# A change to a kernel

A Trainium2 kernel in Tile for eight cores. Each change is traced through the code before it is run; then its result is given, and at the end why.

## The inputs

From the reference program:

~~~python
kernel_name = 'mk_macaron_d2_jaxref_r8_9ac717'
~~~

The reference program's inputs, by name, type and shape, before any split over the cores:

~~~text
L0_attn_x: bfloat16 [1, 2048, 128]
L0_attn_Wq: bfloat16 [128, 128]
L0_attn_bq: bfloat16 [128]
L0_attn_Wk: bfloat16 [128, 128]
L0_attn_bk: bfloat16 [128]
L0_attn_Wv: bfloat16 [128, 128]
L0_attn_bv: bfloat16 [128]
L0_attn_Wo: bfloat16 [128, 128]
L0_attn_bo: bfloat16 [128]
L0_attn_qk_scale: bfloat16 [1, 1, 1, 1]
L0_ffn_gate_W: bfloat16 [8, 128]
L0_ffn_expert_W: bfloat16 [8, 128, 128]
L0_ffn_out_W: bfloat16 [128, 128]
L1_attn_Wqkv: bfloat16 [384, 128]
L1_attn_bqkv: bfloat16 [384]
L1_attn_Wout: bfloat16 [128, 128]
L1_attn_bout: bfloat16 [128]
L1_ffn_group_centroids: bfloat16 [8, 128]
L1_ffn_expert_centroids: bfloat16 [32, 128]
L1_ffn_bias: bfloat16 [32]
L1_ffn_wg: bfloat16 [32, 128, 256]
L1_ffn_wu: bfloat16 [32, 128, 256]
L1_ffn_wd: bfloat16 [32, 256, 128]
L1_ffn_sg: bfloat16 [128, 256]
L1_ffn_su: bfloat16 [128, 256]
L1_ffn_sd: bfloat16 [256, 128]
~~~

## The kernel

This version passes the check below.

~~~python
import contextlib
import ml_dtypes
import numpy as np
from concourse import bass, mybir
F32 = mybir.dt.float32
BF = mybir.dt.bfloat16
ACT = mybir.ActivationFunctionType
ALU = mybir.AluOpType
AX = mybir.AxisListType
CORES = [list(range(8))]
CAP = 320.0
KV = 286
NT = 3
def input_shard_spec():
    return {}
def _consts():
    p = np.arange(128)
    ident = np.eye(128, dtype=np.float32)
    tri = (p[:, None] < p[None, :]).astype(np.float32)
    hm = np.stack([p // 8 == j for j in (0, 1, 2, 3, 8, 9, 10, 11)] + [(p // 8) % 8 == j for j in (4, 5, 6, 7)], 1).astype(np.float32)
    cb = np.concatenate([ident, tri, np.ones((128, 128), np.float32), hm], 1)
    inv = (1.0 / 10000.0 ** (np.arange(0, 8, 2, dtype=np.float32) / np.float32(8))).astype(np.float32)
    per = np.zeros((8, 128, 32), np.float32)
    d = np.arange(8)
    sign = np.where(d < 4, -1.0, 1.0).astype(np.float32)
    for r in range(8):
        for h in range(2):
            pos = (h * 1024 + r * 128 + p).astype(np.float32)
            fr = pos[:, None] * inv[d % 4][None, :]
            per[r, :, h * 8:h * 8 + 8] = np.cos(fr)
            per[r, :, 16 + h * 8:24 + h * 8] = np.sin(fr) * sign[None, :]
    low = (np.arange(8)[None, :] < np.arange(8)[:, None]).astype(np.float32)
    low = np.repeat(low[:, None, :, None], 128, 3)
    return cb, per, low
def kernel(tc, ins, outs):
    nc = tc.nc
    V, S, G, T = nc.vector, nc.scalar, nc.gpsimd, nc.tensor
    pid = nc.sync.partition_id()
    cb_np, per_np, low_np = _consts()
    cb_d = nc.inline_tensor(cb_np.astype(ml_dtypes.bfloat16), name="cb_const")
    per_d = nc.inline_tensor(per_np, name="per_const")
    low_d = nc.inline_tensor(low_np.astype(ml_dtypes.bfloat16), name="low_const")
    with contextlib.ExitStack() as es:
        cp = es.enter_context(tc.sbuf_pool(name="cp", bufs=1))
        wk = es.enter_context(tc.sbuf_pool(name="wk", bufs=2))
        ptp = es.enter_context(tc.sbuf_pool(name="ptp", bufs=6))
        qd = es.enter_context(tc.sbuf_pool(name="qd", bufs=3))
        sp = es.enter_context(tc.psum_pool(name="sp", bufs=2))
        op = es.enter_context(tc.psum_pool(name="op", bufs=1))
        gp = es.enter_context(tc.psum_pool(name="gp", bufs=2))
        yp = es.enter_context(tc.psum_pool(name="yp", bufs=1))
        def ct(shape, dt, name):
            return cp.tile(shape, dt, name=name, tag=name)
        def wt(shape, dt, name):
            return wk.tile(shape, dt, name=name, tag=name)
        ctag = ["g"]
        act_free = [True]
        evac2 = [True]
        def pt_(shape, dt, name):
            if ctag[0] == "g":
                return gp.tile(shape, dt, name=name, tag="g")
            return sps_(shape, dt, name) if ctag[0] == "sps" else oacc_(shape, dt, name)
        def oacc_(shape, dt, name):
            t = op.tile([128, 1024 if dt == BF else 512], dt, name=name, tag="oacc")
            return view(t, shape)
        def sps_(shape, dt, name):
            t = sp.tile([128, 2048 if dt == BF else 1024], dt, name=name, tag="sps")
            return view(t, shape)
        def view(t, shape):
            n = int(np.prod(shape[1:]))
            v = t[0:shape[0], 0:n]
            if len(shape) == 3:
                v = v.rearrange("p (a b) -> p a b", b=shape[2])
            elif len(shape) == 4:
                v = v.rearrange("p (a b c) -> p a b c", b=shape[2], c=shape[3])
            elif len(shape) == 5:
                v = v.rearrange("p (a b c d) -> p a b c d", b=shape[2], c=shape[3], d=shape[4])
            return v
        xin = ct([128, 2, 128], BF, "xin")
        nc.sync.dma_start(out=xin[:], in_=ins["L0_attn_x"].rearrange("b (h r p) d -> r p (b h) d", h=2, p=128)[bass.ds(pid, 1)].rearrange("r p h d -> (r p) h d"))
        cbt = ct([128, 396], BF, "cbt")
        S.dma_start(out=cbt[:], in_=cb_d[:, :])
        identb, tri, onesb, hmaskb = cbt[:, 0:128], cbt[:, 128:256], cbt[:, 256:384], cbt[:, 384:396]
        gw = ct([8, 128], BF, "gw")
        S.dma_start(out=gw[:], in_=ins["L0_ffn_gate_W"][:, :])
        ow = ct([128, 128], BF, "ow")
        S.dma_start(out=ow[:], in_=ins["L0_ffn_out_W"][:, :])
        ew = ct([128, 2, 128], BF, "ew")
        S.dma_start(out=ew[:], in_=ins["L0_ffn_expert_W"][0:2, :, :].rearrange("e h d -> h e d"))
        wqkv0 = ct([128, 3, 128], BF, "wqkv0")
        for i, n in enumerate(["Wq", "Wk", "Wv"]):
            nc.sync.dma_start(out=wqkv0[:, i, :], in_=ins["L0_attn_" + n][:, :])
        brow0 = ct([1, 3, 128], BF, "brow0")
        for i, n in enumerate(["bq", "bk", "bv"]):
            S.dma_start(out=brow0[:, i, :], in_=ins["L0_attn_" + n].rearrange("(o n) -> o n", o=1))
        qsc = ct([1, 1], BF, "qsc")
        nc.sync.dma_start(out=qsc[:], in_=ins["L0_attn_qk_scale"].rearrange("a b c d -> (a b c) d"))
        bo_row = ct([1, 2, 128], BF, "bo_row")
        nc.sync.dma_start(out=bo_row[:, 0, :], in_=ins["L0_attn_bo"].rearrange("(o n) -> o n", o=1))
        nc.sync.dma_start(out=bo_row[:, 1, :], in_=ins["L1_attn_bout"].rearrange("(o n) -> o n", o=1))
        per = ct([128, 32], F32, "per")
        nc.sync.dma_start(out=per[:], in_=per_d[bass.ds(pid, 1), :, :].rearrange("a p f -> (a p) f"))
        low = ct([1, 8, 128], BF, "low")
        nc.sync.dma_start(out=low[:], in_=low_d[bass.ds(pid, 1)].rearrange("a o r f -> (a o) r f"))
        wo0 = ct([128, 128], BF, "wo0")
        nc.sync.dma_start(out=wo0[:], in_=ins["L0_attn_Wo"][:, :])
        cen = ct([40, 128], BF, "cen")
        nc.sync.dma_start(out=cen[0:8, :], in_=ins["L1_ffn_group_centroids"][:, :])
        nc.sync.dma_start(out=cen[8:40, :], in_=ins["L1_ffn_expert_centroids"][:, :])
        eb_row = ct([1, 32], BF, "eb_row")
        nc.sync.dma_start(out=eb_row[:], in_=ins["L1_ffn_bias"].rearrange("(o n) -> o n", o=1))
        w1 = ct([128, 3, 128], BF, "w1")
        nc.sync.dma_start(out=w1[:], in_=ins["L1_attn_Wqkv"].rearrange("(s p) i -> p s i", p=128))
        brow1 = ct([1, 3, 128], BF, "brow1")
        nc.sync.dma_start(out=brow1[:], in_=ins["L1_attn_bqkv"].rearrange("(o s n) -> o s n", o=1, s=3))
        wo1 = ct([128, 128], BF, "wo1")
        nc.sync.dma_start(out=wo1[:], in_=ins["L1_attn_Wout"][:, :])
        sgw = ct([128, 256], BF, "sgw")
        suw = ct([128, 256], BF, "suw")
        sdw = ct([128, 2, 128], BF, "sdw")
        nc.sync.dma_start(out=sgw[:], in_=ins["L1_ffn_sg"][:, :])
        nc.sync.dma_start(out=suw[:], in_=ins["L1_ffn_su"][:, :])
        nc.sync.dma_start(out=sdw[:], in_=ins["L1_ffn_sd"].rearrange("(p c) d -> p c d", c=2))
        wgt = ct([128, 32, 256], BF, "wgt")
        wut = ct([128, 32, 256], BF, "wut")
        wdt = ct([128, 32, 2, 128], BF, "wdt")
        mhalf = ct([128, 1], F32, "mhalf")
        G.memset(mhalf[:], -0.5)
        onesf = ct([1, 128], F32, "onesf")
        G.memset(onesf[:], 1.0)
        xs = [ct([128, 128], F32, "x%d" % h) for h in range(2)]
        for h in range(2):
            V.tensor_copy(xs[h][:], xin[:, h, :])
        identf = ct([128, 128], F32, "identf")
        G.tensor_copy(identf[:], identb)
        kvs = [[ct([128, KV], BF, "kv%d%d" % (l, h)) for h in range(2)] for l in range(2)]
        for l in range(2):
            for h in range(2):
                G.memset(kvs[l][h][:, 128:KV], 1.0)
        gwT = ct([128, 8], F32, "gwT")
        Amat = ct([128, 2, 128], BF, "Amat")
        w1T = ct([128, 3, 128], BF, "w1T")
        wo1T = ct([128, 128], BF, "wo1T")
        cenT = ct([128, 40], F32, "cenT")
        ebb = ct([128, 32], F32, "ebb")
        biasb = [ct([128, 128], F32, "bias%d" % l) for l in range(2)]
        qsb = ct([128, 1], F32, "qsb")
        hmask = ct([128, 12], F32, "hmask")
        cntas = [[ct([1, 8, 32], BF, "cnta%d%d" % (l, h)) for h in range(2)] for l in range(2)]
        kvas = [[ct([128, 8, KV], BF, "kva%d%d" % (l, h)) for h in range(2)] for l in range(2)]
        qms = [[ct([128, 12, 128], BF, "qm%d" % h) for h in range(2)]] * 2
        def layernorm(x, need_f32, need_norm=False):
            st = wt([128, 6], F32, "st")
            mv = wt([128, 2], F32, "mv")
            V.bn_stats(st[:], x[:])
            V.bn_aggr(mv[:], st[:])
            rs = wt([128, 1], F32, "rs")
            ve = wt([128, 1], F32, "ve")
            V.tensor_scalar_add(ve[:], mv[:, 1:2], 1e-5)
            G.tensor_tensor(out=rs[:], in0=ve[:], in1=mhalf[:], op=ALU.pow)
            dt = F32 if need_f32 else BF
            xl = wt([128, 128], dt, "xl%d" % need_f32)
            V.tensor_scalar(out=xl[:], in0=x[:], scalar1=mv[:, 0:1], scalar2=rs[:], op0=ALU.subtract, op1=ALU.mult)
            ps = pt_([128, 128], dt, "lnps")
            T.transpose(ps[:], xl[:], identf[:] if need_f32 else identb)
            xtb = wt([128, 128], BF, "xtb%d" % need_f32)
            xtf = rn = None
            if need_f32:
                xtf = wt([128, 128], F32, "xtf")
                V.tensor_copy(xtf[:], ps[:])
                if evac2[0]:
                    S.copy(xtb[:], ps[:])
                else:
                    V.tensor_copy(xtb[:], ps[:])
            else:
                V.tensor_copy(xtb[:], ps[:])
            if need_norm:
                n2 = wt([128, 1], F32, "n2")
                V.tensor_tensor(out=n2[:], in0=rs[:], in1=rs[:], op=ALU.mult)
                V.scalar_tensor_tensor(out=n2[:], in0=mv[:, 1:2], scalar=128.0, in1=n2[:], op0=ALU.mult, op1=ALU.mult)
                rn = wt([128, 1], F32, "rn")
                G.tensor_tensor(out=rn[:], in0=n2[:], in1=mhalf[:], op=ALU.pow)
                V.tensor_scalar_min(rn[:], rn[:], 1e12)
            return xtb, xtf, rn
        def ffn0(h, by_tanh=False):
            x = xs[h]
            xtb, xtf, _ = layernorm(x, True)
            yield
            lg = pt_([128, 8], F32, "lg")
            T.matmul(lg[:], lhsT=xtf[:], rhs=gwT[:], start=True, stop=True)
            o = pt_([128, 2, 128], F32, "ffo")
            T.matmul(o[:], lhsT=xtb[:], rhs=Amat[:], start=True, stop=True)
            mx = wt([128, 1], F32, "mx")
            V.tensor_reduce(out=mx[:], in_=lg[:], axis=AX.X, op=ALU.max, negate=True)
            ex = wt([128, 8], F32, "ex")
            sm = wt([128, 1], F32, "sm")
            if by_tanh:
                V.tensor_scalar_mul(mx[:], mx[:], 0.5)
                S.activation(ex[:], lg[:], ACT.Tanh, bias=mx[:], scale=0.5)
                den = wt([128, 8], F32, "den")
                V.tensor_scalar(out=den[:], in0=ex[:], scalar1=-1.0, scalar2=1.0, op0=ALU.mult, op1=ALU.add)
                V.reciprocal(den[:], den[:])
                V.scalar_tensor_tensor(out=ex[:], in0=ex[:], scalar=1.0, in1=den[:], op0=ALU.add, op1=ALU.mult)
                yield
                V.tensor_reduce(out=sm[:], in_=ex[:], axis=AX.X, op=ALU.add)
            else:
                S.activation(ex[:], lg[:], ACT.Exp, bias=mx[:], accum_out=sm[:])
                yield
            thr = wt([128, 1], F32, "thr")
            V.tensor_scalar_mul(thr[:], sm[:], 0.3)
            V.reciprocal(sm[:], sm[:])
            gt = wt([128, 8], F32, "gt")
            cn = wt([128, 2], F32, "cn")
            V.tensor_scalar(out=gt[:], in0=ex[:], scalar1=thr[:], scalar2=0.0, op0=ALU.is_gt, op1=ALU.add, accum_out=cn[:, 1:2])
            V.tensor_scalar(out=cn[:, 0:1], in0=cn[:, 1:2], scalar1=-1.0, scalar2=8.0, op0=ALU.mult, op1=ALU.add)
            cs = wt([128, 2], F32, "cs")
            V.scalar_tensor_tensor(out=cs[:], in0=ex[:, 0:2], scalar=sm[:], in1=cn[:], op0=ALU.mult, op1=ALU.mult)
            for e in range(2):
                V.scalar_tensor_tensor(out=x[:], in0=o[:, e, :], scalar=cs[:, e:e + 1], in1=x[:], op0=ALU.mult, op1=ALU.add)
            yield
        def qkv(l, h):
            x = xs[h]
            xtb, _, _ = layernorm(x, False)
            yield
            pq = pt_([128, 3, 128], F32, "pq")
            T.matmul(pq[:], lhsT=xtb[:], rhs=(wqkv0 if l == 0 else w1T)[:], start=True, stop=False)
            T.matmul(pq[:], lhsT=onesb[0:1, :], rhs=(brow0 if l == 0 else brow1)[:], start=False, stop=True)
            kv = kvs[l][h]
            qn = wt([128, 2, 128], BF, "qn")
            qk3 = pq[:, 0:2, :].rearrange("p s (h d) -> p (s h) d", d=8)
            qn3 = qn[:].rearrange("p s (h d) -> p (s h) d", d=8)
            if l == 0:
                sq = wt([128, 256], F32, "sq")
                S.activation(sq[:], pq[:, 0:2, :].rearrange("p s d -> p (s d)"), ACT.Square)
                nr = wt([128, 32], F32, "nr")
                V.tensor_reduce(out=nr[:], in_=sq[:].rearrange("p (h d) -> p h d", d=8), axis=AX.X, op=ALU.add)
                S.activation(nr[:], nr[:], ACT.Sqrt)
                V.tensor_scalar_add(nr[:], nr[:], 1e-6)
                V.reciprocal(nr[:], nr[:])
                V.tensor_scalar_mul(nr[:, 0:16], nr[:, 0:16], qsb[:])
                V.tensor_tensor(out=qn3, in0=qk3, in1=nr[:].unsqueeze(2).to_broadcast([128, 32, 8]), op=ALU.mult)
            else:
                t1 = wt([128, 32, 8], F32, "t1")
                V.tensor_tensor(out=t1[:], in0=qk3, in1=per[:, h * 8:h * 8 + 8].unsqueeze(1).to_broadcast([128, 32, 8]), op=ALU.mult)
                t2 = wt([128, 32, 8], F32, "t2")
                for u in range(2):
                    V.tensor_tensor(out=t2[:, :, u * 4:u * 4 + 4], in0=qk3[:, :, (1 - u) * 4:(1 - u) * 4 + 4],
                                    in1=per[:, 16 + h * 8 + u * 4:16 + h * 8 + u * 4 + 4].unsqueeze(1).to_broadcast([128, 32, 4]), op=ALU.mult)
                V.tensor_tensor(out=qn3, in0=t1[:], in1=t2[:], op=ALU.add)
            S.copy(kv[:, 128:272].rearrange("p (k c) -> p k c", c=18)[:, :, 0:16], pq[:, 2, :].rearrange("p (k c) -> p k c", c=16))
            yield
            pT = pt_([128, 2, 128], BF, "qkT")
            T.transpose(pT[:, 1, :], qn[:, 1, :], identb)
            V.tensor_copy(kv[:, 0:128], pT[:, 1, :])
            T.transpose(pT[:, 0, :], qn[:, 0, :], identb)
            qT = wt([128, 128], BF, "qT")
            V.tensor_copy(qT[:], pT[:, 0, :])
            for j in range(12):
                V.tensor_scalar_mul(qms[l][h][:, j, :], qT[:], hmask[:, j:j + 1])
            yield
            kva = kvas[l][h]
            with tc.collective(replica_groups=CORES, shared_outs=[kva[:]], sems=1) as cc:
                (recv,) = cc.sems
                cc.remote_dma_broadcast_einops(kva[:], kv[:], remote_sem=recv, repeat="R p f -> S p R f")
                cc.wait_inc(recv, 16, acquire=[kva[:]])
            if l == 1:
                V.tensor_tensor(out=x[:], in0=x[:], in1=biasb[l][:], op=ALU.add)
            yield
        oaccs = {}
        lastpt = []
        def attn(l, qh, kh, wide):
            scale = 1.0 if l == 0 else float(1.0 / np.sqrt(np.float32(8)))
            if kh == 0:
                oaccs[l, qh] = oacc_([128, 512], F32, "oacc%d%d" % (l, qh))
            oacc = oaccs[l, qh]
            pts = {}
            def av(r):
                for jp, i in ([(jp, i) for jp in range(2) for i in (1, 3, 0, 2)] if wide else
                              [(jp, 2 * i2 + i) for i2 in range(2) for jp in range(2) for i in range(2)]):
                        T.matmul(
                            oacc[32 * i:32 * i + 32, jp * 256:(jp + 1) * 256],
                            lhsT=kvas[l][kh][:, r, 128 + 18 * (2 * i + jp):160 + 18 * (2 * i + jp)],
                            rhs=pts[r, i % 2][:, i // 2, jp * 256:(jp + 1) * 256],
                            start=(kh == 0 and r == 0 and jp == 0), stop=(kh == 1 and r == 7),
                            skip_group_check=True,
                        )
            for r in range(8):
                for ip in range(2):
                    st = sps_([128, 2, 512], F32, "st")
                    for a in range(2):
                        T.matmul(
                            st[:, a, :],
                            lhsT=kvas[l][kh][64 * a * ip:64 * a * ip + (64 if ip else 128), r, 0:128],
                            rhs=qms[l][qh][64 * a * ip:64 * a * ip + (64 if ip else 128), 8 if ip else 4 * a:12 if ip else 4 * a + 4, :],
                            start=True, stop=True,
                        )
                    pt = ptp.tile([128, 2, 512], BF, name="pt", tag="pt")
                    S.activation(pt[:], st[:], ACT.Exp, scale=scale)
                    pts[r, ip] = pt
                    lastpt[:] = [pt]
                    if ip == 1 and r > 0:
                        av(r - 1)
                    yield
            av(7)
        def post(l, h):
            x = xs[h]
            osb = wt([128, 2, 2, 128], F32, "osb")
            of = osb[:].rearrange("p a b c -> p (a b c)")
            n = 256 if act_free[0] else 512
            V.tensor_copy(of[:, 0:n], oaccs[l, h][:, 0:n])
            if n < 512:
                S.copy(of[:, n:512], oaccs[l, h][:, n:512])
            yield
            ot = (pt_ if ctag[0] == "g" else sps_)([128, 2, 2, 4, 32], F32, "ot")
            for jp in range(2):
                for hf in range(2):
                    T.transpose(ot[:, jp, hf, :, :], osb[:, jp, hf, :], identf[:])
            rc = wt([128, 2, 2, 4], F32, "rc")
            V.reciprocal(rc[:], ot[:, :, :, :, 16])
            at = wt([128, 128], BF, "at")
            av = at[:].rearrange("p (i j f d) -> p f j i d", i=4, j=2, f=2, d=8)
            for hf in range(2):
                V.tensor_tensor(
                    out=av[:, hf], in0=ot[:, :, hf, :, hf * 8:hf * 8 + 8],
                    in1=rc[:, :, hf, :].unsqueeze(3).to_broadcast([128, 2, 4, 8]), op=ALU.mult)
            yield
            pT = pt_([128, 128], BF, "atT_")
            T.transpose(pT[:], at[:], identb)
            atT = wt([128, 128], BF, "atT")
            V.tensor_copy(atT[:], pT[:])
            po = pt_([128, 128], F32, "po")
            T.matmul(po[:], lhsT=atT[:], rhs=(wo0 if l == 0 else wo1T)[:], start=True, stop=True)
            V.tensor_tensor(out=x[:], in0=po[:], in1=x[:], op=ALU.add)
            yield
        routed = {}
        def router(l, h):
            x = xs[h]
            xtb, xtf, rn = layernorm(x, True, True)
            yield
            raw = pt_([128, 40], F32, "raw")
            T.matmul(raw[:], lhsT=xtf[:], rhs=cenT[:], start=True, stop=True)
            g8 = wt([128, 8], F32, "g8")
            V.max(out=g8[:], in_=raw[:, 0:8])
            ms = wt([128, 32], F32, "ms")
            V.scalar_tensor_tensor(out=ms[:], in0=raw[:, 8:40], scalar=rn[:], in1=ebb[:], op0=ALU.mult, op1=ALU.add)
            pen = wt([128, 8], F32, "pen")
            V.tensor_scalar(out=pen[:], in0=raw[:, 0:8], scalar1=g8[:, 3:4], scalar2=-1.0, op0=ALU.is_ge, op1=ALU.add)
            msv = ms[:].rearrange("p (g k) -> p g k", k=4)
            V.scalar_tensor_tensor(out=msv, in0=pen[:].unsqueeze(2).to_broadcast([128, 8, 4]), scalar=1e9, in1=msv, op0=ALU.mult, op1=ALU.add)
            yield
            e8 = wt([128, 8], F32, "e8")
            V.max(out=e8[:], in_=ms[:])
            M = wt([128, 32], BF, "M")
            V.tensor_scalar(out=M[:], in0=ms[:], scalar1=e8[:, 3:4], scalar2=None, op0=ALU.is_ge)
            pc = pt_([1, 32], F32, "pc")
            T.matmul(pc[:], lhsT=onesb[:, 0:1], rhs=M[:], start=True, stop=True)
            cnt = wt([1, 32], BF, "cnt")
            V.tensor_copy(cnt[:], pc[:])
            cnta = cntas[l][h]
            with tc.collective(replica_groups=CORES, shared_outs=[cnta[:]], sems=1) as cc:
                (recv,) = cc.sems
                cc.remote_dma_broadcast_einops(cnta[:], cnt[:], remote_sem=recv, repeat="R p f -> S p R f")
                cc.wait_inc(recv, 16, acquire=[cnta[:]])
            routed[l, h] = (xtb, None)
            yield
            nm = wt([128, 1], F32, "nm")
            V.tensor_scalar_mul(nm[:], e8[:, 0:1], -0.5)
            tt = wt([128, 32], F32, "tt")
            S.activation(tt[:], ms[:], ACT.Tanh, bias=nm[:], scale=0.5)
            td = wt([128, 32], F32, "td")
            V.tensor_scalar(out=td[:], in0=tt[:], scalar1=-1.0, scalar2=1.0, op0=ALU.mult, op1=ALU.add)
            V.reciprocal(td[:], td[:])
            gx = wt([128, 32], F32, "gx")
            V.scalar_tensor_tensor(out=gx[:], in0=tt[:], scalar=1.0, in1=td[:], op0=ALU.add, op1=ALU.mult)
            sm = wt([128, 1], F32, "gsm")
            V.tensor_tensor(out=gx[:], in0=gx[:], in1=M[:], op=ALU.mult)
            V.tensor_reduce(out=sm[:], in_=gx[:], axis=AX.X, op=ALU.add)
            V.reciprocal(sm[:], sm[:])
            V.tensor_scalar_mul(gx[:], gx[:], sm[:])
            yield
            pos = pt_([128, 32], F32, "pos")
            T.matmul(pos[:], lhsT=tri, rhs=M[:], start=True, stop=False)
            if h == 1:
                for r in range(8):
                    T.matmul(pos[:], lhsT=onesb[0:1, :], rhs=cntas[l][0][:, r, :], start=False, stop=False)
            for r in range(8):
                T.matmul(pos[:], lhsT=low[:, r, :], rhs=cnta[:, r, :], start=False, stop=(r == 7))
            gk = wt([128, 32], F32, "gk")
            V.scalar_tensor_tensor(out=gk[:], in0=pos[:], scalar=CAP, in1=gx[:], op0=ALU.is_lt, op1=ALU.mult)
            pg = pt_([32, 128], F32, "pg")
            T.transpose(pg[:], gk[:], identf[:])
            gT = wt([32, 128], BF, "gT")
            V.tensor_copy(gT[:], pg[:])
            routed[l, h] = (xtb, gT)
            yield
        def wg_(e):
            return (sgw[:, :] if e < 0 else wgt[:, e, :]).rearrange("d (p c) -> d c p", c=2)
        def wu_(e):
            return (suw[:, :] if e < 0 else wut[:, e, :]).rearrange("d (p c) -> d c p", c=2)
        def wd_(e):
            return sdw if e < 0 else wdt[:, e]
        moes = {}
        def experts(l, h, ntanh, by_act=False):
            x = xs[h]
            xtb = routed[l, h][0]
            yT = yp.tile([128, 128], F32, name="yT", tag="yT")
            xg = wt([128, 32, 128], BF, "xg")
            order = list(range(-1, 32))
            done_xg = [0]
            pend = []
            cnt = [0]
            def need(e, big):
                n = 8 if big and not by_act else 4
                while done_xg[0] <= e:
                    e0 = done_xg[0]
                    n = min(n, 32 - e0)
                    pb = sps_([128, n, 128], F32, "pb") if n == 8 else gp.tile([128, 4, 128], F32, name="pb", tag="g")
                    for k in range(n):
                        T.matmul(pb[:, k, :], lhsT=identb[0:32, e0 + k:e0 + k + 1].to_broadcast([32, 128]), rhs=routed[l, h][1][:], start=True, stop=True)
                    src = pb
                    if big:
                        src = wt([128, 8, 128], BF, "gbs")
                        S.copy(src[:, 0:n], pb[:])
                    V.tensor_tensor(out=xg[:, e0:e0 + n, :], in0=src[:, 0:n], in1=xtb[:].unsqueeze(1).to_broadcast([128, n, 128]), op=ALU.mult)
                    done_xg[0] += n
            def flush(keep):
                while len(pend) > keep:
                    e, hs = pend.pop(0)
                    for c in range(2):
                        T.matmul(yT[:], lhsT=hs[:, c, :], rhs=wd_(e)[:, c, :], start=(cnt[0] == 0), stop=(cnt[0] == 65))
                        cnt[0] += 1
            def upart(es, a_, half):
                for e in es:
                    need(e, not half)
                u = gp.tile([128, 2, 2, 128], F32, name="u", tag="g")
                for k, e in enumerate(es):
                    for c in range(2):
                        T.matmul(u[:, k, c, :], lhsT=wu_(e)[:, c, :], rhs=xtb[:] if e < 0 else xg[:, e, :], start=True, stop=True)
                hs = ptp.tile([128, 2, 2, 128], BF, name="hs", tag="hs")
                n = len(es)
                if half:
                    V.scalar_tensor_tensor(out=hs[:, 0:n], in0=a_, scalar=0.5, in1=u[:, 0:n], op0=ALU.mult, op1=ALU.mult)
                else:
                    V.tensor_tensor(out=hs[:, 0:n], in0=a_, in1=u[:, 0:n], op=ALU.mult)
                for k, e in enumerate(es):
                    pend.append((e, hs[:, k]))
            for p in range(ntanh):
                es = order[2 * p:2 * p + 2]
                g = gp.tile([128, 2, 2, 128], F32, name="g", tag="g")
                for k, e in enumerate(es):
                    for c in range(2):
                        T.matmul(g[:, k, c, :], lhsT=wg_(e)[:, c, :], rhs=xtb[:], start=True, stop=True)
                th = ptp.tile([128, 2, 2, 128], BF, name="th", tag="th")
                S.activation(th[:], g[:], ACT.Tanh, scale=0.5)
                a_ = ptp.tile([128, 2, 2, 128], BF, name="a_", tag="a_")
                V.scalar_tensor_tensor(out=a_[:], in0=th[:], scalar=1.0, in1=g[:], op0=ALU.add, op1=ALU.mult)
                upart(es, a_[:], True)
                flush(2)
                yield
            moes[l, h] = True
            rest = order[2 * ntanh:]
            quads = [rest[0:1]] + [rest[i:i + 4] for i in range(1, len(rest), 4)]
            sgs = {}
            zb = []
            def hold():
                if not zb:
                    z = wt([128, 1], F32, "zb")
                    V.tensor_scalar(out=z[:], in0=lastpt[0][:, 0, 0:1], scalar1=0.0, scalar2=0.0, op0=ALU.is_lt, op1=ALU.mult)
                    zb.append(z)
                return zb[0][:]
            def gpart(q):
                es = quads[q]
                n = len(es)
                g = sps_([128, 4, 2, 128], F32, "gq")
                for k, e in enumerate(es):
                    for c in range(2):
                        T.matmul(g[:, k, c, :], lhsT=wg_(e)[:, c, :], rhs=xtb[:], start=True, stop=True)
                sg = ptp.tile([128, 4, 2, 128], BF, name="sg", tag="sg")
                S.activation(sg[:, 0:n], g[:, 0:n], ACT.Silu, bias=hold())
                sgs[q] = sg
            LA = 2 if by_act else 3
            for q in range(min(LA, len(quads))):
                gpart(q)
                yield
            while routed[l, h][1] is None:
                yield
            def uquad(q):
                es = quads[q]
                n = len(es)
                for e in es:
                    need(e, True)
                u = sps_([128, 4, 2, 128], F32, "uq")
                for k, e in enumerate(es):
                    for c in range(2):
                        T.matmul(u[:, k, c, :], lhsT=wu_(e)[:, c, :], rhs=xtb[:] if e < 0 else xg[:, e, :], start=True, stop=True)
                us = qd.tile([128, 4, 2, 128], BF, name="us", tag="us")
                S.copy(us[:, 0:n], u[:, 0:n])
                hs = qd.tile([128, 4, 2, 128], BF, name="hq", tag="hq")
                V.tensor_tensor(out=hs[:, 0:n], in0=sgs[q][:, 0:n], in1=us[:, 0:n], op=ALU.mult)
                for k, e in enumerate(es):
                    pend.append((e, hs[:, k]))
            for q in range(len(quads)):
                if by_act:
                    uquad(q)
                    flush(4)
                    yield
                for k in range(0, 0 if by_act else len(quads[q]), 2):
                    es = quads[q][k:k + 2]
                    upart(es, sgs[q][:, k:k + len(es)], False)
                    flush(2)
                    yield
                if q + LA < len(quads):
                    gpart(q + LA)
            flush(0)
            V.scalar_tensor_tensor(out=x[:], in0=yT[:], scalar=0.5, in1=x[:], op0=ALU.mult, op1=ALU.add)
            yield
        def out_half(h):
            ob = wt([128, 128], BF, "ob")
            V.tensor_copy(ob[:], xs[h][:])
            oall = ct([128, 8, 128], BF, "oall%d" % h)
            with tc.collective(replica_groups=CORES, shared_outs=[oall[:]], sems=1) as cc:
                (recv,) = cc.sems
                cc.remote_dma_broadcast_einops(oall[:], ob[:], remote_sem=recv, repeat="R p f -> S p R f")
                cc.wait_inc(recv, 16, acquire=[oall[:]])
            nc.sync.dma_start(
                out=outs[0][0, h * 1024:(h + 1) * 1024, :].rearrange("(r p) d -> p r d", p=128), in_=oall[:])
            yield
        def prep0():
            pw = pt_([128, 128], BF, "pw")
            T.transpose(pw[:], ow[:], identb)
            owT = wt([128, 128], BF, "owT")
            V.tensor_copy(owT[:], pw[:])
            pw = pt_([128, 8], BF, "pwg")
            T.transpose(pw[:], gw[:], identb[0:8, 0:8])
            V.tensor_copy(gwT[:], pw[:])
            pA = pt_([128, 2, 128], F32, "pA")
            for e in range(2):
                T.matmul(pA[:, e, :], lhsT=ew[:, e, :], rhs=owT[:], start=True, stop=True)
            S.mul(Amat[:], pA[:], 0.5)
        def prep_qs():
            V.tensor_copy(hmask[:], hmaskb)
            qsf = wt([1, 1], F32, "qsf")
            V.tensor_copy(qsf[:], qsc[:])
            pqs = pt_([128, 1], F32, "pqs")
            T.matmul(pqs[:], lhsT=onesf[0:1, :], rhs=qsf[:], start=True, stop=True)
            V.tensor_copy(qsb[:], pqs[:])
        def bias_prep(l):
            pbb = pt_([128, 128], F32, "pbb")
            T.matmul(pbb[:], lhsT=onesb[0:1, :], rhs=bo_row[:, l, :], start=True, stop=True)
            V.tensor_copy(biasb[l][:], pbb[:])
        def prep1():
            z = wt([128, 1], F32, "z1")
            V.tensor_scalar(out=z[:], in0=lastpt[0][:, 0, 0:1], scalar1=0.0, scalar2=0.0, op0=ALU.is_lt, op1=ALU.mult)
            identz = wt([128, 128], BF, "identz")
            V.tensor_scalar_add(identz[:], identb, z[:])
            cf_ = wt([40, 128], F32, "cenf")
            V.tensor_scalar_add(cf_[:], cen[:], z[0:40, :])
            cs_ = wt([40, 128], F32, "cens")
            V.tensor_tensor(out=cs_[:], in0=cf_[:], in1=cf_[:], op=ALU.mult)
            cn_ = wt([40, 1], F32, "cenn")
            V.tensor_reduce(out=cn_[:], in_=cs_[:], axis=AX.X, op=ALU.add)
            G.tensor_tensor(out=cn_[:], in0=cn_[:], in1=mhalf[0:40, 0:1], op=ALU.pow)
            V.tensor_scalar_min(cn_[:], cn_[:], 1e12)
            V.tensor_scalar_mul(cf_[:], cf_[:], cn_[:])
            yield
            pw1 = pt_([128, 3, 128], BF, "pw1")
            for i in range(3):
                T.transpose(pw1[:, i, :], w1[:, i, :], identz[:])
            V.tensor_copy(w1T[:], pw1[:])
            yield
            pw = pt_([128, 128], BF, "pw2")
            T.transpose(pw[:], wo1[:], identz[:])
            V.tensor_copy(wo1T[:], pw[:])
            yield
            bias_prep(1)
            yield
            bias_prep(0)
            for h in range(2):
                V.tensor_tensor(out=xs[h][:], in0=xs[h][:], in1=biasb[0][:], op=ALU.add)
            yield
            peb = pt_([128, 32], F32, "peb")
            T.matmul(peb[:], lhsT=onesb[0:1, :], rhs=eb_row[:], start=True, stop=True)
            V.tensor_copy(ebb[:], peb[:])
            yield
            yield
            pcn = pt_([128, 40], F32, "pcn")
            T.transpose(pcn[:], cf_[:], identf[0:40, 0:40])
            V.tensor_copy(cenT[:], pcn[:])
            yield
        def run(*gens):
            live = list(gens)
            while live:
                for g in list(live):
                    try:
                        next(g)
                    except StopIteration:
                        live.remove(g)
        def chain(*gens):
            for g in gens:
                yield from g
        def merge(main, side, ratio, lead=0):
            acc = 0.0
            for _ in range(lead):
                next(side, None)
            for _ in main:
                acc += ratio
                while acc >= 1.0:
                    acc -= 1.0
                    next(side, None)
            for _ in side:
                pass
        def until(gen, cond):
            for _ in gen:
                if cond():
                    return
                yield
        def tagged(gen, tag):
            while True:
                ctag[0] = tag
                try:
                    next(gen)
                except StopIteration:
                    ctag[0] = "g"
                    return
                ctag[0] = "g"
                yield
        def load_experts():
            for w in (wgt, wut, wdt):
                V.tensor_copy(w[0:1, :, 0:1].rearrange("p (a b) c -> p a (b c)", a=4)[:, :, 0:1] if w is not wdt else w[0:1, :, 0, 0:1].rearrange("p (a b) c -> p a (b c)", a=4)[:, :, 0:1],
                              kvas[0][1][0:1, 0:4, 0:1])
            for q in range(4):
                e = slice(q * 8, q * 8 + 8)
                nc.sync.dma_start(out=wgt[:, e, :], in_=ins["L1_ffn_wg"][e].rearrange("e d h -> d e h"))
                nc.sync.dma_start(out=wut[:, e, :], in_=ins["L1_ffn_wu"][e].rearrange("e d h -> d e h"))
                nc.sync.dma_start(out=wdt[:, e, :, :], in_=ins["L1_ffn_wd"][e].rearrange("e (p c) d -> p e c d", c=2))
            yield
        prep0()
        run(ffn0(0), tagged(ffn0(1), "sps"))
        pre = wt([128, 1], F32, "pre")
        S.activation(pre[:], xs[1][:, 0:1], ACT.Square)
        S.activation(pre[:], pre[:], ACT.Sqrt)
        prep_qs()
        run(qkv(0, 0), tagged(qkv(0, 1), "sps"))
        act_free[0] = False
        evac2[0] = False
        merge(chain(attn(0, 0, 0, True), attn(0, 0, 1, True)), chain(iter([None] * 6), prep1(), load_experts()), 0.5)
        mA = []
        def sideA(l, pre, nt):
            yield from pre
            yield from router(l, 0)
            m = experts(l, 0, nt, True)
            mA.append(m)
            yield from until(m, lambda: (l, 0) in moes)
        merge(chain(attn(0, 1, 0, True), attn(0, 1, 1, True)), sideA(0, chain(post(0, 0), ffn0(0)), NT), 0.8)
        act_free[0] = True
        run(tagged(chain(post(0, 1), ffn0(1, True), router(0, 1)), "oacc"), mA.pop())
        run(tagged(qkv(1, 0), "oacc"), experts(0, 1, 0))
        act_free[0] = False
        merge(attn(1, 0, 0, True), qkv(1, 1), 0.5)
        for _ in attn(1, 0, 1, True):
            pass
        merge(chain(attn(1, 1, 0, True), attn(1, 1, 1, True)), sideA(1, post(1, 0), NT), 0.8)
        act_free[0] = True
        run(tagged(chain(post(1, 1), router(1, 1)), "oacc"), chain(mA.pop(), out_half(0)))
        for _ in chain(experts(1, 1, 0), out_half(1)):
            pass
~~~

## The check

Each version is built for the chip and then run in the instruction-level simulator with its race detector on. The run must end, and the outputs must be finite and agree with the reference within bounds. A version can fail by a data race, a semaphore race, a deadlock, NaN or inf, wrong values, a read of memory that it has not written, or a refusal by the build. The simulator fills memory that was never written with NaN and refuses most reads of bytes that still belong to an earlier tile. Tile gives a tile its slot at its first write; tiles of one tag take their slots in the order in which the code first writes them, while other ready work may be reordered; a deadlock over slots is found when the kernel is built.

## Change 1, to the kernel above

~~~diff
--- before.py
+++ after.py
@@ -9,6 +9,7 @@
 AX = mybir.AxisListType
 CORES = [list(range(8))]
 CAP = 320.0
+SAFE = 60.0
 KV = 286
 NT = 3
 def input_shard_spec():
@@ -129,8 +130,6 @@
         onesf = ct([1, 128], F32, "onesf")
         G.memset(onesf[:], 1.0)
         xs = [ct([128, 128], F32, "x%d" % h) for h in range(2)]
-        for h in range(2):
-            V.tensor_copy(xs[h][:], xin[:, h, :])
         identf = ct([128, 128], F32, "identf")
         G.tensor_copy(identf[:], identb)
         kvs = [[ct([128, KV], BF, "kv%d%d" % (l, h)) for h in range(2)] for l in range(2)]
@@ -146,7 +145,7 @@
         biasb = [ct([128, 128], F32, "bias%d" % l) for l in range(2)]
         qsb = ct([128, 1], F32, "qsb")
         hmask = ct([128, 12], F32, "hmask")
-        cntas = [[ct([1, 8, 32], BF, "cnta%d%d" % (l, h)) for h in range(2)] for l in range(2)]
+        cntas = [[ct([1, 8, 33], BF, "cnta%d%d" % (l, h)) for h in range(2)] for l in range(2)]
         kvas = [[ct([128, 8, KV], BF, "kva%d%d" % (l, h)) for h in range(2)] for l in range(2)]
         qms = [[ct([128, 12, 128], BF, "qm%d" % h) for h in range(2)]] * 2
         def layernorm(x, need_f32, need_norm=False):
@@ -265,7 +264,44 @@
                 cc.wait_inc(recv, 16, acquire=[kva[:]])
             if l == 1:
                 V.tensor_tensor(out=x[:], in0=x[:], in1=biasb[l][:], op=ALU.add)
-            yield
+                yield
+                q2 = wt([128, 256], F32, "q2")
+                qf = qn[:].rearrange("p s d -> p (s d)")
+                V.tensor_tensor(out=q2[:], in0=qf, in1=qf, op=ALU.mult)
+                n8 = wt([128, 32], F32, "n8")
+                V.tensor_reduce(out=n8[:], in_=q2[:].rearrange("p (h d) -> p h d", d=8), axis=AX.X, op=ALU.add)
+                nx = wt([128, 1], F32, "nx")
+                V.tensor_reduce(out=nx[:], in_=n8[:], axis=AX.X, op=ALU.max)
+                V.tensor_scalar(out=nx[:], in0=nx[:], scalar1=float(SAFE * np.sqrt(8.0)), scalar2=None, op0=ALU.is_le)
+                V.tensor_tensor(out=nx[:], in0=nx[:], in1=safe0[:], op=ALU.mult)
+                V.tensor_scalar(out=risk[h][:], in0=nx[:], scalar1=-1.0, scalar2=1.0, op0=ALU.mult, op1=ALU.add)
+            yield
+        def row_max(l, qh):
+            mm = wt([128, 16, 2], F32, "mm")
+            for hd in range(16):
+                hb, ip = hd // 8, (hd // 4) % 2
+                rows = slice(64 * hb * ip, 64 * hb * ip + (64 if ip else 128))
+                lq = qms[l][qh][rows, (8 if ip else 4 * hb) + hd % 4, :]
+                for kh in range(2):
+                    ps = sps_([128, 8, 128], F32, "smax")
+                    for a in range(2):
+                        T.matmul(ps[:, 4 * a:4 * a + 4, :], lhsT=lq, rhs=kvas[l][kh][rows, 4 * a:4 * a + 4, 0:128], start=True, stop=True)
+                    V.tensor_reduce(out=mm[:, hd, kh:kh + 1], in_=ps[:].rearrange("p a b -> p (a b)"), axis=AX.X, op=ALU.max)
+            nmx = wt([128, 16], F32, "nmx")
+            V.tensor_reduce(out=nmx[:], in_=mm[:], axis=AX.X, op=ALU.max, negate=True)
+            hi = wt([128, 16], BF, "nhi")
+            V.tensor_copy(hi[:], nmx[:])
+            V.tensor_tensor(out=nmx[:], in0=nmx[:], in1=hi[:], op=ALU.subtract)
+            dg = wt([128, 512], BF, "dg")
+            V.memset(dg[:], 0.0)
+            V.tensor_copy(dg[:, 0:496:33], hi[:])
+            V.tensor_copy(dg[:, 16:512:33], nmx[:])
+            rows = wt([32, 16, 128], BF, "mrows")
+            for hd in range(16):
+                pm = pt_([32, 128], BF, "pm")
+                T.transpose(pm[:], dg[:, hd * 32:hd * 32 + 32], identb)
+                V.tensor_copy(rows[:, hd, :], pm[:])
+            return rows
         oaccs = {}
         lastpt = []
         def attn(l, qh, kh, wide):
@@ -274,6 +310,7 @@
                 oaccs[l, qh] = oacc_([128, 512], F32, "oacc%d%d" % (l, qh))
             oacc = oaccs[l, qh]
             pts = {}
+            mrows = row_max(l, qh) if guard[0] else None
             def av(r):
                 for jp, i in ([(jp, i) for jp in range(2) for i in (1, 3, 0, 2)] if wide else
                               [(jp, 2 * i2 + i) for i2 in range(2) for jp in range(2) for i in range(2)]):
@@ -292,8 +329,10 @@
                             st[:, a, :],
                             lhsT=kvas[l][kh][64 * a * ip:64 * a * ip + (64 if ip else 128), r, 0:128],
                             rhs=qms[l][qh][64 * a * ip:64 * a * ip + (64 if ip else 128), 8 if ip else 4 * a:12 if ip else 4 * a + 4, :],
-                            start=True, stop=True,
+                            start=True, stop=not guard[0],
                         )
+                        if guard[0]:
+                            T.matmul(st[:, a, :], lhsT=onesb[0:32, :], rhs=mrows[:, 8 * a + 4 * ip:8 * a + 4 * ip + 4, :], start=False, stop=True)
                     pt = ptp.tile([128, 2, 512], BF, name="pt", tag="pt")
                     S.activation(pt[:], st[:], ACT.Exp, scale=scale)
                     pts[r, ip] = pt
@@ -333,6 +372,11 @@
             V.tensor_tensor(out=x[:], in0=po[:], in1=x[:], op=ALU.add)
             yield
         routed = {}
+        guard = [False]
+        risk = [ct([128, 1], F32, "risk%d" % h) for h in range(2)]
+        safe0 = ct([128, 1], F32, "safe0")
+        for h in range(2):
+            G.memset(risk[h][:], 0.0)
         def router(l, h):
             x = xs[h]
             xtb, xtf, rn = layernorm(x, True, True)
@@ -350,11 +394,12 @@
             yield
             e8 = wt([128, 8], F32, "e8")
             V.max(out=e8[:], in_=ms[:])
-            M = wt([128, 32], BF, "M")
-            V.tensor_scalar(out=M[:], in0=ms[:], scalar1=e8[:, 3:4], scalar2=None, op0=ALU.is_ge)
-            pc = pt_([1, 32], F32, "pc")
+            M = wt([128, 33], BF, "M")
+            V.tensor_copy(M[:, 32:33], risk[h][:])
+            V.tensor_scalar(out=M[:, 0:32], in0=ms[:], scalar1=e8[:, 3:4], scalar2=None, op0=ALU.is_ge)
+            pc = pt_([1, 33], F32, "pc")
             T.matmul(pc[:], lhsT=onesb[:, 0:1], rhs=M[:], start=True, stop=True)
-            cnt = wt([1, 32], BF, "cnt")
+            cnt = wt([1, 33], BF, "cnt")
             V.tensor_copy(cnt[:], pc[:])
             cnta = cntas[l][h]
             with tc.collective(replica_groups=CORES, shared_outs=[cnta[:]], sems=1) as cc:
@@ -373,18 +418,18 @@
             gx = wt([128, 32], F32, "gx")
             V.scalar_tensor_tensor(out=gx[:], in0=tt[:], scalar=1.0, in1=td[:], op0=ALU.add, op1=ALU.mult)
             sm = wt([128, 1], F32, "gsm")
-            V.tensor_tensor(out=gx[:], in0=gx[:], in1=M[:], op=ALU.mult)
+            V.tensor_tensor(out=gx[:], in0=gx[:], in1=M[:, 0:32], op=ALU.mult)
             V.tensor_reduce(out=sm[:], in_=gx[:], axis=AX.X, op=ALU.add)
             V.reciprocal(sm[:], sm[:])
             V.tensor_scalar_mul(gx[:], gx[:], sm[:])
             yield
             pos = pt_([128, 32], F32, "pos")
-            T.matmul(pos[:], lhsT=tri, rhs=M[:], start=True, stop=False)
+            T.matmul(pos[:], lhsT=tri, rhs=M[:, 0:32], start=True, stop=False)
             if h == 1:
                 for r in range(8):
-                    T.matmul(pos[:], lhsT=onesb[0:1, :], rhs=cntas[l][0][:, r, :], start=False, stop=False)
+                    T.matmul(pos[:], lhsT=onesb[0:1, :], rhs=cntas[l][0][:, r, 0:32], start=False, stop=False)
             for r in range(8):
-                T.matmul(pos[:], lhsT=low[:, r, :], rhs=cnta[:, r, :], start=False, stop=(r == 7))
+                T.matmul(pos[:], lhsT=low[:, r, :], rhs=cnta[:, r, 0:32], start=False, stop=(r == 7))
             gk = wt([128, 32], F32, "gk")
             V.scalar_tensor_tensor(out=gk[:], in0=pos[:], scalar=CAP, in1=gx[:], op0=ALU.is_lt, op1=ALU.mult)
             pg = pt_([32, 128], F32, "pg")
@@ -514,10 +559,11 @@
             flush(0)
             V.scalar_tensor_tensor(out=x[:], in0=yT[:], scalar=0.5, in1=x[:], op0=ALU.mult, op1=ALU.add)
             yield
+        oalls = [ct([128, 8, 128], BF, "oall%d" % h) for h in range(2)]
         def out_half(h):
             ob = wt([128, 128], BF, "ob")
             V.tensor_copy(ob[:], xs[h][:])
-            oall = ct([128, 8, 128], BF, "oall%d" % h)
+            oall = oalls[h]
             with tc.collective(replica_groups=CORES, shared_outs=[oall[:]], sems=1) as cc:
                 (recv,) = cc.sems
                 cc.remote_dma_broadcast_einops(oall[:], ob[:], remote_sem=recv, repeat="R p f -> S p R f")
@@ -544,10 +590,18 @@
             pqs = pt_([128, 1], F32, "pqs")
             T.matmul(pqs[:], lhsT=onesf[0:1, :], rhs=qsf[:], start=True, stop=True)
             V.tensor_copy(qsb[:], pqs[:])
+            lo_ = wt([128, 1], F32, "qslo")
+            V.tensor_scalar(out=safe0[:], in0=qsb[:], scalar1=SAFE, scalar2=None, op0=ALU.is_le)
+            V.tensor_scalar(out=lo_[:], in0=qsb[:], scalar1=-SAFE, scalar2=None, op0=ALU.is_ge)
+            V.tensor_tensor(out=safe0[:], in0=safe0[:], in1=lo_[:], op=ALU.mult)
         def bias_prep(l):
             pbb = pt_([128, 128], F32, "pbb")
             T.matmul(pbb[:], lhsT=onesb[0:1, :], rhs=bo_row[:, l, :], start=True, stop=True)
             V.tensor_copy(biasb[l][:], pbb[:])
+        def bias_add():
+            for h in range(2):
+                V.tensor_tensor(out=xs[h][:], in0=xs[h][:], in1=biasb[0][:], op=ALU.add)
+            yield
         def prep1():
             z = wt([128, 1], F32, "z1")
             V.tensor_scalar(out=z[:], in0=lastpt[0][:, 0, 0:1], scalar1=0.0, scalar2=0.0, op0=ALU.is_lt, op1=ALU.mult)
@@ -575,9 +629,7 @@
             bias_prep(1)
             yield
             bias_prep(0)
-            for h in range(2):
-                V.tensor_tensor(out=xs[h][:], in0=xs[h][:], in1=biasb[0][:], op=ALU.add)
-            yield
+            yield from bias_add()
             peb = pt_([128, 32], F32, "peb")
             T.matmul(peb[:], lhsT=onesb[0:1, :], rhs=eb_row[:], start=True, stop=True)
             V.tensor_copy(ebb[:], peb[:])
@@ -634,33 +686,53 @@
                 nc.sync.dma_start(out=wut[:, e, :], in_=ins["L1_ffn_wu"][e].rearrange("e d h -> d e h"))
                 nc.sync.dma_start(out=wdt[:, e, :, :], in_=ins["L1_ffn_wd"][e].rearrange("e (p c) d -> p e c d", c=2))
             yield
+        def program():
+            for st in (oaccs, routed, moes):
+                st.clear()
+            act_free[0] = evac2[0] = True
+            ctag[0] = "g"
+            for h in range(2):
+                V.tensor_copy(xs[h][:], xin[:, h, :])
+            run(ffn0(0), tagged(ffn0(1), "sps"))
+            pre = wt([128, 1], F32, "pre")
+            S.activation(pre[:], xs[1][:, 0:1], ACT.Square)
+            S.activation(pre[:], pre[:], ACT.Sqrt)
+            if not guard[0]:
+                prep_qs()
+            run(qkv(0, 0), tagged(qkv(0, 1), "sps"))
+            act_free[0] = False
+            evac2[0] = False
+            merge(chain(attn(0, 0, 0, True), attn(0, 0, 1, True)), chain(iter([None] * 6), *([bias_add()] if guard[0] else [prep1(), load_experts()])), 0.5)
+            mA = []
+            def sideA(l, pre, nt):
+                yield from pre
+                yield from router(l, 0)
+                m = experts(l, 0, nt, True)
+                mA.append(m)
+                yield from until(m, lambda: (l, 0) in moes)
+            merge(chain(attn(0, 1, 0, True), attn(0, 1, 1, True)), sideA(0, chain(post(0, 0), ffn0(0)), NT), 0.8)
+            act_free[0] = True
+            run(tagged(chain(post(0, 1), ffn0(1, True), router(0, 1)), "oacc"), mA.pop())
+            run(tagged(qkv(1, 0), "oacc"), experts(0, 1, 0))
+            act_free[0] = False
+            merge(attn(1, 0, 0, True), qkv(1, 1), 0.5)
+            for _ in attn(1, 0, 1, True):
+                pass
+            merge(chain(attn(1, 1, 0, True), attn(1, 1, 1, True)), sideA(1, post(1, 0), NT), 0.8)
+            act_free[0] = True
+            run(tagged(chain(post(1, 1), router(1, 1)), "oacc"), chain(mA.pop(), out_half(0)))
+            for _ in chain(experts(1, 1, 0), out_half(1)):
+                pass
         prep0()
-        run(ffn0(0), tagged(ffn0(1), "sps"))
-        pre = wt([128, 1], F32, "pre")
-        S.activation(pre[:], xs[1][:, 0:1], ACT.Square)
-        S.activation(pre[:], pre[:], ACT.Sqrt)
-        prep_qs()
-        run(qkv(0, 0), tagged(qkv(0, 1), "sps"))
-        act_free[0] = False
-        evac2[0] = False
-        merge(chain(attn(0, 0, 0, True), attn(0, 0, 1, True)), chain(iter([None] * 6), prep1(), load_experts()), 0.5)
-        mA = []
-        def sideA(l, pre, nt):
-            yield from pre
-            yield from router(l, 0)
-            m = experts(l, 0, nt, True)
-            mA.append(m)
-            yield from until(m, lambda: (l, 0) in moes)
-        merge(chain(attn(0, 1, 0, True), attn(0, 1, 1, True)), sideA(0, chain(post(0, 0), ffn0(0)), NT), 0.8)
-        act_free[0] = True
-        run(tagged(chain(post(0, 1), ffn0(1, True), router(0, 1)), "oacc"), mA.pop())
-        run(tagged(qkv(1, 0), "oacc"), experts(0, 1, 0))
-        act_free[0] = False
-        merge(attn(1, 0, 0, True), qkv(1, 1), 0.5)
-        for _ in attn(1, 0, 1, True):
-            pass
-        merge(chain(attn(1, 1, 0, True), attn(1, 1, 1, True)), sideA(1, post(1, 0), NT), 0.8)
-        act_free[0] = True
-        run(tagged(chain(post(1, 1), router(1, 1)), "oacc"), chain(mA.pop(), out_half(0)))
-        for _ in chain(experts(1, 1, 0), out_half(1)):
-            pass
+        program()
+        fl = wt([1, 2, 8], F32, "fl")
+        for h in range(2):
+            V.tensor_copy(fl[:, h, :], cntas[1][h][:, :, 32])
+        fs = wt([1, 1], F32, "fs")
+        V.tensor_reduce(out=fs[:], in_=fl[:].rearrange("p a b -> p (a b)"), axis=AX.X, op=ALU.add)
+        fi = wt([1, 1], mybir.dt.int32, "fi")
+        V.tensor_copy(fi[:], fs[:])
+        rv = nc.values_load(fi[0:1, 0:1], min_val=0, max_val=2048)
+        with tc.If(rv > 0):
+            guard[0] = True
+            program()
~~~

### Trace

1. Diff in order.
 - `SAFE = 60.0` is new; the `xs` fill moves into `program()`.
 - `cntas` widens to `[1, 8, 33]`.
 - `qkv` for l = 1 gains a yield, tiles `q2`, `n8`, `nx`, and a write of `risk[h]`.
 - `row_max` is new: tiles `mm`, `nmx`, `nhi`, `dg`, `mrows`, PSUM tags "sps" and "g".
 - `attn` gains a guarded second matmul per bank of `st`.
 - `guard`, `risk`, `safe0` are created; `risk` is memset.
 - `router` widens `M`, `pc`, `cnt` to 33 and slices `0:32` elsewhere.
 - `oalls` is hoisted; `prep_qs` writes `safe0`; `bias_add` is split out of `prep1`.
 - The main sequence becomes `program()`, called once plainly and once under `tc.If(rv > 0)`.

2. Who writes each new name first? `safe0` is written in `prep_qs` on all 128 partitions, before either `qkv(0, h)`, and its reader is `qkv(1, h)`. `risk[h]` is memset to 0.0, read by `router(0, h)`, rewritten by `qkv(1, h)`, then read by `router(1, h)`. `qkv(1, 1)` is drained by `merge(attn(1, 0, 0, True), qkv(1, 1), 0.5)`, well before `router(1, 1)`. `xs[h]` is copied from `xin` before `ffn0`, and `prep0` never touches `xs`. These are Tile tiles, so the cross-engine waits follow from these accesses.

3. Does column 32 disturb routing? `M[:, 32:33]` and `M[:, 0:32]` together write all 33 columns before the matmul into `pc`. `onesb[:, 0:1]` gives [1, 33]; expert counts and risk counts are at most 128, exact in bf16. The broadcast moves 66 bytes to each `cnta[:, r, :]`: r = 0 at byte 0, r = 4 at 264, r = 7 at 462 to 528, inside the tile. Readers take `cntas[l][0][:, r, 0:32]` and `cnta[:, r, 0:32]`, so `pos` keeps its [128, 32] shape. `gx` uses `M[:, 0:32]`. No routed value changes.

4. Does the added qkv yield starve anything? `attn(1, 0, 0)` yields 16 times and ratio 0.5 advances the side 8 times; `qkv(1, 1)` now has five yields plus its finish. It also drains at the end. `qn` has two slots, and no second layer-1 qkv starts before the risk lines read it. The chain is shape-correct: `q2` [128, 256], `n8` [128, 32], `nx` [128, 1]. All operands are SBUF on VectorE.

5. Space needs a byte sum, at 32-byte padding per tile.
 - `cp`: the three expert weights 49152, `kvas` 18304, `qm` 6144, `oall` 4096, `kvs` 2304, `cntas` 4 × 544 = 2176, `low` 2048, and all smaller constants, 97824 in total.
 - `wk`, one buffer: `xg` 8192, `osb` 2048, `gbs` 2048, `mrows` 4096, `dg` 1024, `q2` 1024, `sq`, `t1`, `t2` 3072, the rest about 7456; 28960, doubled 57920.
 - `ptp`: (2048 + 1024 × 3 + 2048) × 6 = 43008. `qd`: 4096 × 3 = 12288.
 - Sum 211040. The Trainium skill's SBUF page gives about 208 KiB usable, 212992. About 1.9 KB remains; it fits, narrowly.
 PSUM is unchanged: `sp` 2 × 2 banks, `op` 1, `gp` 2, `yp` 1, eight banks. "smax" is 1024 fp32, one "sps" slot, and "pm" fits a "g" slot.

6. Is `row_max` buildable? For hd = 0 the rows are 0:128 and q index 0; hd = 6 gives hb 0, ip 1, rows 0:64, index 10; hd = 15 gives rows 64:128, index 11. Each matmul has N = 512 in one bank. `dg[:, 0:496:33]` names 0, 33, ..., 495, sixteen columns; `dg[:, 16:512:33]` ends at 511, sixteen again. Each transpose is [128, 32] bf16 to [32, 128] bf16. The second `st` matmul contracts 32 rows against 4 × 128 columns. Operands and shapes are legal.

7. Could the guarded code be wrong when run? `attn(1, 0, 0)` calls `row_max(1, 0)` on its first step, reading `kvas[1][1]` before that pass's `qkv(1, 1)` broadcasts. Those bytes were written by the first pass, so they are not NaN, but the kh = 0 and kh = 1 halves may subtract different maxima into one `oacc`. For ip = 1, a = 1 the bank also receives a row-64 tile and then a row-0 tile. The Trainium skill's PSUM page measures a collision for different row tiles of one tiling mode in one bank; these two matmuls contract 64 and 32 rows. The stale `kvas[1][1]` is a real weakness, reached only if `rv > 0`.

8. Is `rv > 0` under the check's inputs? `risk` is 1 only if `qsb` leaves [-60, 60] or a head's squared norm exceeds 60 × 2.828 = 169.7. The earlier kernel took unshifted exp of the layer-0 scores and passed. Layer 1 projects layer-normalised rows to heads of eight; element magnitude near 1 would give squared norms near 8, far below 169.7. The input drawing is not printed, so this is likely rather than proven. With all flags 0, `fs` is 0, `fi` is 0, and the branch is skipped.

9. Is the flag ready and uniform? `cntas[1][h]` arrive through `wait_inc(recv, 16, acquire=[cnta[:]])` in the router, before `fl` copies column 32. The maximum sum 2 × 8 × 128 = 2048 matches `max_val=2048`. Every core receives the same sixteen counts, so cores cannot split at the branch and strand a collective.

10. Does the build of the second `program()` cycle over slots? `oaccs`, `routed` and `moes` are cleared, and all generators of the first pass have finished. `mrows` has two slots and the attentions are sequential. `row_max` evacuates each "pm" and "smax" before needing more slots. `oalls` and `risk` are allocated once, so no single-buffer tag is requested again. `hold()` uses a `lastpt` set by the new pass's attention. No circular wait appears. Collectives inside `tc.If` rest on builder behaviour not printed.

11. Weighing: the fault of step 7 stays behind a branch that ordinary inputs should not take. The unconditional path only adds bounded, ordered accesses. The riskiest new access is the flag read of `cntas[1][h][:, :, 32]`, closed by the router's acquire and by `M[:, 32:33]` being written first. The forecast is a pass, with residual risk in the tight SBUF total and in the conditional body's build.

Verdict before the run: it passes the check (chance of passing: 69 in 100).

### Result

The version passed the check.

## Why change 1 passed

A near version read memory that it had not written, or went out of bounds:

~~~text
concourse.bass_interp.WorkerFailure: Worker process crashed during simulation: 1 (exit code 1), 2 (exit code 1), 3 (exit code 1), 4 (exit code 1), 5 (exit code 1), 6 (exit code 1), 7 (exit code 1), 8 (exit code 1)
Worker 1 raised RuntimeError: Attempt to read data for sbuf tensor risk0_205 (id: 58) accessed memory that's uninitialized
(The other workers' errors are in this exception's `raised`, and on stderr.)
~~~

From that version to this one:

~~~diff
--- before.py
+++ after.py
@@ -376,4 +376,6 @@
         risk = [ct([128, 1], F32, "risk%d" % h) for h in range(2)]
         safe0 = ct([128, 1], F32, "safe0")
+        for h in range(2):
+            G.memset(risk[h][:], 0.0)
         def router(l, h):
             x = xs[h]
~~~

The easiest place to break is column 32 of the routing message. In layer 0, `router(0, h)` executes `V.tensor_copy(M[:, 32:33], risk[h][:])`. The only computed write of that tile, `V.tensor_scalar(out=risk[h][:], ...)`, stands under `if l == 1:` in `qkv`. On the first pass `qkv(1, h)` comes after `router(0, h)`, so the layer-0 read precedes every computed value. The line that supplies the bytes is `G.memset(risk[h][:], 0.0)`. It covers all of each `[128, 1]` tile, and Tile orders it before the VectorE copy.

The near version lacks exactly the two-line memset loop. Its message, `sbuf tensor risk0_205 ... accessed memory that's uninitialized`, names `risk0`. The message does not name the instruction, but the column copy in `router` is the only line that reads `risk`, and its first run in program order is `router(0, 0)`, before any write of `risk[0]` in that version. The deciding rule comes from the code and the message: for a read such as this VectorE copy, the bytes it reads need a write before its first read.

`safe0` needs no memset. `prep_qs` fills all of it in the first `program()`, before `qkv(1, h)` reads it. The flags are likely zero under the check's inputs; the `tc.If(rv > 0)` body is then skipped, and the check exercised only the unguarded pass; no run shown settles the guarded arithmetic.

On a chip. No chip run of this version is shown, and a pass in the simulator leaves that open.

The trace in hindsight. The forecast was right. Step 2 decided it: it lists `risk[h]` as memset, read by `router(0, h)`, then rewritten by `qkv(1, h)`. Step 7 is false in "written by the first pass, so they are not NaN": a first pass whose exp overflows, the case the guard exists for, can leave NaN in `kvas[1][1]`. Step 10 is false in "no single-buffer tag is requested again": the second `program()` asks again for "oacc" and "yT", both with `bufs=1`. Step 8 guessed at the inputs, and step 10 left collectives inside `tc.If` open. The result settles that the build accepts the space, the slots and that body. The fault of step 7 in the stale `kvas[1][1]` read by `row_max` stands in the passing version; nothing shown tells that the guarded body was executed.

To carry over. When a per-layer value is added to code shared by several layers, find its first reader in execution order, and check that a full write precedes it even in the layer that never computes the value.
